# Unit 1's key projection in the first unit's TensorE schedule, with the matching SP transpose order

A Trainium2 kernel in raw Bass, reviewed for correctness before it was run.

## The reference

~~~python
import numpy as np
import jax
import jax.numpy as jnp
def _softmax(x, axis=-1):
    return jax.nn.softmax(x, axis=axis)
def _gelu(x):
    return jax.nn.gelu(x, approximate=True)
def _silu(x):
    return jax.nn.silu(x)
def _sigmoid(x):
    return jax.nn.sigmoid(x)
def _layernorm(x, axis=-1, eps=1e-05):
    m = jnp.mean(x, axis=axis, keepdims=True)
    v = jnp.var(x, axis=axis, keepdims=True)
    return (x - m) / jnp.sqrt(v + eps)
def _scatter_add(tgt, idx, src, axis=0):
    return tgt.at[idx].add(src)
def _segment_sum(src, seg, n):
    return jax.ops.segment_sum(src, seg, n)
kernel_name = 'mk_cond_seq_d2_seqx_r2_87fb6e'
def setup_inputs(seed: int=0):
    np.random.seed(seed)
    _w = jnp.asarray
    def _rec_inputs():
        import jax
        import jax.numpy as jnp
        _rk = jax.random.key(seed)
        x = 7.22e-05 + 1 * jax.random.normal(jax.random.fold_in(_rk, 1), (8, 512, 512), jnp.float32)
        _lenS = 512 - jax.random.randint(jax.random.fold_in(_rk, 7), (8,), 0, max(1, 512 // 4) + 1, jnp.int32)
        _lenS2 = 512 - jax.random.randint(jax.random.fold_in(_rk, 8), (8,), 0, max(1, 512 // 4) + 1, jnp.int32)
        cond_2048 = 0.00782532 + 1.00527 * jax.random.normal(jax.random.fold_in(_rk, 11), (8, 1024), jnp.float32)
        _validS = jnp.arange(512)[None, :] < _lenS[:, None]
        _validS2 = jnp.arange(512)[None, :] < _lenS2[:, None]
        _causal = jnp.tril(jnp.ones((512, 512), dtype=bool))
        mask_BxSx1_fk1 = jnp.where(jnp.ones((8, 512, 1), dtype=bool), 1.0, 0.0).astype(jnp.float32)
        mask_BxS_ik0 = jnp.where(jnp.broadcast_to(_validS[:, :], (8, 512)), 0, 1).astype(jnp.int32)
        return (x, cond_2048, mask_BxSx1_fk1, mask_BxS_ik0)
    x, cond_2048, mask_BxSx1_fk1, mask_BxS_ik0 = _rec_inputs()
    def _L0_cond_setup():
        import jax, jax.numpy as jnp
        import numpy as np
        B, T, D, H, TE = (4, 1024, 512, 8, 1024)
        EPS = 1e-05
        def _ln(x, w, b):
            m = jnp.mean(x, axis=-1, keepdims=True)
            v = jnp.mean((x - m) ** 2, axis=-1, keepdims=True)
            return (x - m) * jax.lax.rsqrt(v + EPS) * w + b
        key = jax.random.key(seed)
        ks = jax.random.split(key, 16)
        s = 0.02
        inp = {'x': jax.random.normal(ks[0], (B, T, D), jnp.float32), 'emb': jax.random.normal(ks[1], (B, TE), jnp.float32), 'src_mask': (jax.random.uniform(ks[2], (B, T, 1)) > 0.2).astype(jnp.float32), 'num_head': H, 'ln_w': jnp.ones((D,), jnp.float32), 'ln_b': jnp.zeros((D,), jnp.float32), 'Wq': jax.random.normal(ks[3], (D, D), jnp.float32) * s, 'bq': jnp.zeros((D,), jnp.float32), 'Wk': jax.random.normal(ks[4], (D, D), jnp.float32) * s, 'bk': jnp.zeros((D,), jnp.float32), 'Wv': jax.random.normal(ks[5], (D, D), jnp.float32) * s, 'bv': jnp.zeros((D,), jnp.float32), 'W_emb': jax.random.normal(ks[6], (TE, 2 * D), jnp.float32) * s, 'b_emb': jnp.zeros((2 * D,), jnp.float32), 'ln2_w': jnp.ones((D,), jnp.float32), 'ln2_b': jnp.zeros((D,), jnp.float32), 'W_out': jax.random.normal(ks[7], (D, D), jnp.float32) * s, 'b_out': jnp.zeros((D,), jnp.float32)}
        return inp
    _L0_cond_all = _L0_cond_setup()
    _L0_cond_in = {k: v for k, v in _L0_cond_all.items() if k in ('ln_w', 'ln_b', 'Wq', 'bq', 'Wk', 'bk', 'Wv', 'bv', 'W_emb', 'b_emb', 'ln2_w', 'ln2_b', 'W_out', 'b_out')}
    del _L0_cond_all
    def _L1_cond_setup():
        import jax, jax.numpy as jnp
        import numpy as np
        H = 16
        LN_EPS = 1e-05
        def _layernorm(x, scale, bias):
            mu = jnp.mean(x, axis=-1, keepdims=True)
            var = jnp.var(x, axis=-1, keepdims=True)
            return (x - mu) * jax.lax.rsqrt(var + LN_EPS) * scale + bias
        key = jax.random.key(seed)
        ks = jax.random.split(key, 8)
        B, T, D, E = (4, 2048, 512, 1024)
        s = 0.02
        return {'x': jax.random.normal(ks[0], (B, T, D), jnp.float32), 'emb': jax.random.normal(ks[1], (B, E), jnp.float32), 'src_mask': jax.random.randint(ks[2], (B, T), 0, 2).astype(jnp.int32), 'norm_scale': jnp.ones((D,), jnp.float32), 'norm_bias': jnp.zeros((D,), jnp.float32), 'Wq': jax.random.normal(ks[3], (D, D), jnp.float32) * s, 'bq': jnp.zeros((D,), jnp.float32), 'Wk': jax.random.normal(ks[4], (D, D), jnp.float32) * s, 'bk': jnp.zeros((D,), jnp.float32), 'Wv': jax.random.normal(ks[5], (D, D), jnp.float32) * s, 'bv': jnp.zeros((D,), jnp.float32), 'film_emb_W': jax.random.normal(ks[6], (E, 2 * D), jnp.float32) * s, 'film_emb_b': jnp.zeros((2 * D,), jnp.float32), 'film_norm_scale': jnp.ones((D,), jnp.float32), 'film_norm_bias': jnp.zeros((D,), jnp.float32), 'film_out_W': jax.random.normal(ks[7], (D, D), jnp.float32) * s, 'film_out_b': jnp.zeros((D,), jnp.float32)}
    _L1_cond_all = _L1_cond_setup()
    _L1_cond_in = {k: v for k, v in _L1_cond_all.items() if k in ('norm_scale', 'norm_bias', 'Wq', 'bq', 'Wk', 'bk', 'Wv', 'bv', 'film_emb_W', 'film_emb_b', 'film_norm_scale', 'film_norm_bias', 'film_out_W', 'film_out_b')}
    del _L1_cond_all
    return {'x': x, 'cond_2048': cond_2048, 'mask_BxSx1_fk1': mask_BxSx1_fk1, 'mask_BxS_ik0': mask_BxS_ik0, 'L0_cond_ln_w': _L0_cond_in['ln_w'], 'L0_cond_ln_b': _L0_cond_in['ln_b'], 'L0_cond_Wq': _L0_cond_in['Wq'], 'L0_cond_bq': _L0_cond_in['bq'], 'L0_cond_Wk': _L0_cond_in['Wk'], 'L0_cond_bk': _L0_cond_in['bk'], 'L0_cond_Wv': _L0_cond_in['Wv'], 'L0_cond_bv': _L0_cond_in['bv'], 'L0_cond_W_emb': _L0_cond_in['W_emb'], 'L0_cond_b_emb': _L0_cond_in['b_emb'], 'L0_cond_ln2_w': _L0_cond_in['ln2_w'], 'L0_cond_ln2_b': _L0_cond_in['ln2_b'], 'L0_cond_W_out': _L0_cond_in['W_out'], 'L0_cond_b_out': _L0_cond_in['b_out'], 'L1_cond_norm_scale': _L1_cond_in['norm_scale'], 'L1_cond_norm_bias': _L1_cond_in['norm_bias'], 'L1_cond_Wq': _L1_cond_in['Wq'], 'L1_cond_bq': _L1_cond_in['bq'], 'L1_cond_Wk': _L1_cond_in['Wk'], 'L1_cond_bk': _L1_cond_in['bk'], 'L1_cond_Wv': _L1_cond_in['Wv'], 'L1_cond_bv': _L1_cond_in['bv'], 'L1_cond_film_emb_W': _L1_cond_in['film_emb_W'], 'L1_cond_film_emb_b': _L1_cond_in['film_emb_b'], 'L1_cond_film_norm_scale': _L1_cond_in['film_norm_scale'], 'L1_cond_film_norm_bias': _L1_cond_in['film_norm_bias'], 'L1_cond_film_out_W': _L1_cond_in['film_out_W'], 'L1_cond_film_out_b': _L1_cond_in['film_out_b']}
def reference(x, cond_2048, mask_BxSx1_fk1, mask_BxS_ik0, L0_cond_ln_w, L0_cond_ln_b, L0_cond_Wq, L0_cond_bq, L0_cond_Wk, L0_cond_bk, L0_cond_Wv, L0_cond_bv, L0_cond_W_emb, L0_cond_b_emb, L0_cond_ln2_w, L0_cond_ln2_b, L0_cond_W_out, L0_cond_b_out, L1_cond_norm_scale, L1_cond_norm_bias, L1_cond_Wq, L1_cond_bq, L1_cond_Wk, L1_cond_bk, L1_cond_Wv, L1_cond_bv, L1_cond_film_emb_W, L1_cond_film_emb_b, L1_cond_film_norm_scale, L1_cond_film_norm_bias, L1_cond_film_out_W, L1_cond_film_out_b):
    import jax
    import jax.numpy as jnp
    def _L0_cond_ref(x, emb, src_mask, num_head, ln_w, ln_b, Wq, bq, Wk, bk, Wv, bv, W_emb, b_emb, ln2_w, ln2_b, W_out, b_out):
        import jax, jax.numpy as jnp
        import numpy as np
        B, T, D, H, TE = (4, 1024, 512, 8, 1024)
        EPS = 1e-05
        def _ln(x, w, b):
            m = jnp.mean(x, axis=-1, keepdims=True)
            v = jnp.mean((x - m) ** 2, axis=-1, keepdims=True)
            return (x - m) * jax.lax.rsqrt(v + EPS) * w + b
        b, t, d = x.shape
        h = num_head
        dh = d // h
        xn = _ln(x, ln_w, ln_b)
        q = xn @ Wq + bq
        k = xn @ Wk + bk + (1.0 - src_mask) * -1000000.0
        q = jax.nn.softmax(q.reshape(b, t, h, dh), axis=-1)
        k = jax.nn.softmax(k.reshape(b, t, h, dh), axis=1)
        v = ((xn @ Wv + bv) * src_mask).reshape(b, t, h, dh)
        att = jnp.einsum('bnhd,bnhl->bhdl', k, v)
        y = jnp.einsum('bnhd,bhdl->bnhl', q, att).reshape(b, t, d)
        emb_out = (jax.nn.silu(emb) @ W_emb + b_emb)[:, None, :]
        scale, shift = jnp.split(emb_out, 2, axis=2)
        hh = _ln(y, ln2_w, ln2_b) * (1.0 + scale) + shift
        hh = jax.nn.silu(hh) @ W_out + b_out
        return x + hh
    def _L1_cond_ref(x, emb, src_mask, norm_scale, norm_bias, Wq, bq, Wk, bk, Wv, bv, film_emb_W, film_emb_b, film_norm_scale, film_norm_bias, film_out_W, film_out_b):
        import jax, jax.numpy as jnp
        import numpy as np
        H = 16
        LN_EPS = 1e-05
        def _layernorm(x, scale, bias):
            mu = jnp.mean(x, axis=-1, keepdims=True)
            var = jnp.var(x, axis=-1, keepdims=True)
            return (x - mu) * jax.lax.rsqrt(var + LN_EPS) * scale + bias
        B, T, D = x.shape
        dh = D // H
        xn = _layernorm(x, norm_scale, norm_bias)
        q = xn @ Wq + bq
        k = xn @ Wk + bk
        v = xn @ Wv + bv
        mask = (src_mask == 1)[:, :, None]
        k = jnp.where(mask, -jnp.inf, k)
        v = jnp.where(mask, 0.0, v)
        q = q.reshape(B, T, H, dh).transpose(0, 2, 1, 3)
        k = k.reshape(B, T, H, dh).transpose(0, 2, 1, 3)
        v = v.reshape(B, T, H, dh).transpose(0, 2, 1, 3)
        q = jax.nn.softmax(q, axis=-1)
        k = jax.nn.softmax(k, axis=2)
        attn = jnp.einsum('bhse,bhsd->bhed', k, v)
        y = jnp.einsum('bhtd,bhed->bhte', q, attn)
        y = y.transpose(0, 2, 1, 3).reshape(B, T, D)
        emb_out = jax.nn.silu(emb) @ film_emb_W + film_emb_b
        scale, shift = jnp.split(emb_out, 2, axis=-1)
        h = _layernorm(y, film_norm_scale, film_norm_bias) * (1.0 + scale[:, None, :]) + shift[:, None, :]
        h = jax.nn.silu(h) @ film_out_W + film_out_b
        return x + h
    x = _L0_cond_ref(x, cond_2048, mask_BxSx1_fk1, 8, L0_cond_ln_w, L0_cond_ln_b, L0_cond_Wq, L0_cond_bq, L0_cond_Wk, L0_cond_bk, L0_cond_Wv, L0_cond_bv, L0_cond_W_emb, L0_cond_b_emb, L0_cond_ln2_w, L0_cond_ln2_b, L0_cond_W_out, L0_cond_b_out)
    x = _L1_cond_ref(x, cond_2048, mask_BxS_ik0, L1_cond_norm_scale, L1_cond_norm_bias, L1_cond_Wq, L1_cond_bq, L1_cond_Wk, L1_cond_bk, L1_cond_Wv, L1_cond_bv, L1_cond_film_emb_W, L1_cond_film_emb_b, L1_cond_film_norm_scale, L1_cond_film_norm_bias, L1_cond_film_out_W, L1_cond_film_out_b)
    return x
_drawn_inputs = setup_inputs
def setup_inputs(seed=0):
    import zlib
    import numpy as np
    out = dict(_drawn_inputs(seed))
    spreads = {'L0_cond_ln_w': (1.0, 0.6),
     'L0_cond_ln_b': (0.0, 0.1),
     'L0_cond_bq': (0.0, 0.8),
     'L0_cond_bk': (0.0, 2.0),
     'L0_cond_bv': (0.0, 0.1),
     'L0_cond_b_emb': (0.0, 0.1),
     'L0_cond_ln2_w': (1.0, 0.2),
     'L0_cond_ln2_b': (0.0, 0.1),
     'L0_cond_b_out': (0.0, 0.1),
     'L1_cond_norm_scale': (1.0, 0.2),
     'L1_cond_norm_bias': (0.0, 0.1),
     'L1_cond_bq': (0.0, 0.296),
     'L1_cond_bk': (0.0, 2.0),
     'L1_cond_bv': (0.0, 0.1),
     'L1_cond_film_emb_b': (0.0, 0.1),
     'L1_cond_film_norm_scale': (1.0, 0.2),
     'L1_cond_film_norm_bias': (0.0, 0.305),
     'L1_cond_film_out_b': (0.0, 0.1)}
    factors = {'L0_cond_Wq': 8.0, 'L0_cond_Wk': 8.0}
    for name, (base, spread) in spreads.items():
        noise = np.random.default_rng([zlib.crc32(name.encode()), seed]).standard_normal(out[name].shape)
        drawn = base * np.exp(spread * noise) if base else spread * noise
        out[name] = jnp.asarray(drawn.astype(out[name].dtype))
    for name, factor in factors.items():
        out[name] = (out[name] * factor).astype(out[name].dtype)
    return out
~~~

## The kernel before

This version passed the check below.

Parts that the change does not touch are left out, as marked.

~~~python
from contextlib import ExitStack
import concourse.bass as bass
from concourse import mybir
P = 128
LAYERS = 2
B, S, D, E = 8, 512, 512, 1024
T = S // P
C = D // P
KE = E // P
UNITS = LAYERS * B
LAST = UNITS - 1
HEADS = (8, 16)
EPS = 1e-5
RING = 6
HALF = P // 2
UP = 2.0**13
X_UP = 2.0**11
NORM_MAX = float(D) ** 0.5 * 1.001
ONE = 2.0**15
LN_ONE = 10.397207708399179
MASK_ADD = 1e6
MASKED_OUT = -3e38
EXP_BITS = 0x7F800000
TINY = 2.0**-38
# ... lines 25 to 27 left out
ALU = mybir.AluOpType
ACT = mybir.ActivationFunctionType
AX_X = mybir.AxisListType.X
LN_W, LN_B, B_K, LN2_W, LN2_B, B_EMB = 0, 4, 8, 12, 16, 20
COLS = 28
V_BOUND, FILM = 4, 5
XR = 4
K_, V_, Q_, O_ = range(4)
PREPARED = ((K_, Q_, V_, O_), (K_, V_, Q_, O_))
Q_FIRST = (0, LAST)
PREP = 3
def layer_of(u):
    return u // B
def tiles_of(name, unit, which=range(4)):
# ... lines 42 to 54 left out
BANKS = {"K": (0, 1, 2, 3), "first": (4, 5, 0, 1), "second": (2, 3, 4, 5), "O": (2, 3, 0, 1), "Y": (2, 3, 4, 5), "next": (0, 1, 0, 1), "last": (2, 3, 4, 5)}
# ... lines 56 to 65 left out
PLACES = [place for u in range(UNITS + 1) for place in order(u)]
# ... lines 67 to 76 left out
def build(nc, x_d, emb_d, mask0_d, mask1_d, w_d, bias_d, wemb_d, cols_d, ident_d, blocks_d, out_d):
    with ExitStack() as ctx:
        def sb(name, shape, dt):
            return ctx.enter_context(nc.sbuf_tensor("sb_" + name, shape, dt))
        def sem(name):
            return ctx.enter_context(nc.semaphore(name))
# ... lines 83 to 158 left out
        ring_banks = ctx.enter_context(nc.psum_tensor("ring", [P, RING, 512], F32))
        ring = [ring_banks[:, i, :] for i in range(RING)]
        att_ps = ctx.enter_context(nc.psum_tensor("att_ps", [P, C, P], F32))
        film_ps = ctx.enter_context(nc.psum_tensor("film_ps", [P, 512], F32))
        film_d = nc.dram_tensor("film_rows", (LAYERS, B, 2, D), F32, kind="Internal").ap()
        mask_d = nc.dram_tensor("mask_terms", (LAYERS, B, S), F32, kind="Internal").ap()
        def bank(name, i, unit):
            return ring[bank_of(name, i, unit)]
        def y_at(t):
# ... lines 168 to 185 left out
        htok_f32 = htok[:].rearrange("p n t d -> p (n t d)").bitcast(F32).rearrange("p (t d) -> p t d", t=T)
        xt_hi, xt_lo = xt_parts[:, 0], xt_parts[:, 1]
        ht_hi, ht_lo = ht_parts[:, 0], ht_parts[:, 1]
        ht_f32 = ht_parts[:].rearrange("p n t c m -> p (n t c m)").bitcast(F32).rearrange("p (t d) -> p t d", t=T)
# ... lines 190 to 192 left out
        emb, emb_half, emb_tanh = (flat(att)[:, i * KE * B:(i + 1) * KE * B].rearrange("p (k b) -> p k b", k=KE) for i in range(3))
        film_part = [slice(c * 32, c * 32 + 32) for c in range(C)]
        def v_of(u):
            return {0: ht_f32, LAST: tok_f32.rearrange("p (t d) -> p t d", t=T)}.get(u, v_or_q)
# ... lines 197 to 205 left out
        def xt(u, t):
            return x[:, u % XR * T + t, :]
        w_hi = ([w[:] for w in w_hi0], [w_hi1[:, m] for m in range(3)] + [w_hi0[K_][:]])
        w_lo = ([w[:] for w in w_lo0], [w_lo1[:, m] for m in range(3)] + [w_lo0[K_][:]])
        stages = ((w_stage, v_parts, kt_or_y, w_stage), (w_stage, wemb, w_stage, wemb))
        film_w = [w[:].rearrange("p m c n -> p (m c n)").bitcast(F32).rearrange("p (k n) -> p k n", k=KE - 2) for w in (w_hi1, w_lo1)]
# ... lines 212 to 260 left out
        xh_ready, xp_hi_ready, xp_lo_ready = sem("xh_ready"), sem("xp_hi_ready"), sem("xp_lo_ready")
        x0_hi_ready, x0_lo_ready, xt_hi_ready, xt_lo_ready = sem("x0_hi_ready"), sem("x0_lo_ready"), sem("xt_hi_ready"), sem("xt_lo_ready")
        y_stats_ready, y_mv_ready, y_var_ready, y_rstd_ready = (
            sem("y_stats_ready"), sem("y_mv_ready"), sem("y_var_ready"), sem("y_rstd_ready"))
# ... lines 265 to 277 left out
        def freed_by(stage, unit):
            if stage == "V":
                return v_lo_ready if layer_of(unit) else v_biased
            return {"K": k_masked, "Q": q_exp, "O": x_new, "Y": y_scaled}[stage]
        block = ctx.enter_context(nc.Block())
# ... lines 283 to 285 left out
        def _(sp):
            def load_mask(u):
                if u == 1:
                    sp.wait_ge(mask_stored, 32)
                else:
                    sp.wait_ge(k_masked, 4 * (u - 1))
                sp.dma_start(mask_add[:, u % 2, :], mask_d[layer_of(u), u % B:u % B + 1, :].broadcast_to([P, S])).then_inc(mask_loaded, 16)
            def load_w(layer, m):
                if m == O_:
# ... lines 295 to 302 left out
                    return
                sp.dma_start(stages[layer][m][:], w_d[layer][m].rearrange("(c p) n -> p c n", p=P)).then_inc(w_loaded[m], 16)
            def load_row(dst, src, loaded):
                sp.dma_start(dst, src.rearrange("(a d) -> a d", a=1).broadcast_to([P, D])).then_inc(loaded, 16)
            def load_film_w(layer, half):
                rows = wemb_d[layer].rearrange("(k p) n -> p k n", p=P)[:, :, half * D:half * D + D]
                sp.dma_start(film_w[half], rows[:, 0:KE - 2, :]).then_inc(film_w_loaded[layer][half], 16)
                sp.dma_start(wemb[:, 2 * half:2 * half + 2, :], rows[:, KE - 2:KE, :]).then_inc(film_w_loaded[layer][half], 16)
            def load_x(u):
                src = x_d[u] if u < B else out_d[u - B]
                sp.dma_start(xu(u), src.rearrange("(t p) d -> p t d", p=P)).then_inc(x_loaded[u % XR], 16)
            def load_rows(u):
                layer = layer_of(u)
                sp.wait_ge(film_stored, 64 * (layer + 1))
                sp.dma_start(rows_now[:], film_d[layer, u % B:u % B + 1].broadcast_to([P, 2, D])).then_inc(rows_loaded, 16)
            def store_table(layer):
                sp.wait_ge(film_ready, layer + 1)
                for c in range(C):
                    rows = film_part[c].start
                    out = film_d[layer].rearrange("b n (j c e) -> c b n j e", j=2, c=C)[c]
                    sp.dma_start(out, film[rows:rows + B].rearrange("b n (j e) -> b n j e", j=2)).then_inc(film_stored, 16)
            def turn(out, source, ready, value, turned):
                sp.wait_ge(ready, value)
                sp.sem_inc(turn_allowed, 1)
                sp.dma_start_transpose(out, source).then_inc(turned, 16)
            def blocks_of(out):
                return out.rearrange("p (n m) -> p n m", m=P)
            def turn_h(u):
                if u == 1:
                    sp.wait_ge(v_lo_ready, 4)
                else:
                    sp.wait_ge(done["O"], 4 * (u - 1))
                sp.wait_ge(h_lo_ready, 4 * u)
                turn(ht_hi.rearrange("p t c m -> p (t c) m"), flat_h[0], h_hi_ready, 4 * u, ht_hi_ready)
                turn(ht_lo.rearrange("p t c m -> p (t c) m"), flat_h[1], h_lo_ready, 4 * u, ht_lo_ready)
            def turn_k(u):
                if u == 0:
                    sp.wait_ge(q0_ready, 1)
                turn(blocks_of(kt_hi), kq_hi[:], k_hi_ready, 4 * (u + 1), kt_hi_ready)
                turn(blocks_of(kt_lo), k_lo, k_lo_ready, 4 * (u + 1), kt_lo_ready)
            def turn_x(u, j):
                sp.wait_ge(done["V" if u in Q_FIRST else "Q"], 4 * u + 2 * j + 2)
                for out, source, ready, turned in ((xt_hi, flat_x[0], xp_hi_ready, xt_hi_ready), (xt_lo, flat_x[1], xp_lo_ready, xt_lo_ready)):
                    turn(out[:, 2 * j:2 * j + 2].rearrange("p t c m -> p (t c) m"), source[:, 2 * j * D:2 * (j + 1) * D],
                         ready, 4 * u + 2 * j + 2, turned)
            def turn_q(u):
                sp.wait_ge(kt_hi_ready, 16 * (u + 1))
                sp.wait_ge(kt_lo_ready, 16 * (u + 1))
                turn(blocks_of(qt_hi), kq_hi[:], q_hi_ready, 4 * (u + 1), qt_hi_ready)
                turn(blocks_of(qt_lo), q_lo, q_lo_ready, 4 * (u + 1), qt_lo_ready)
            def first_step():
                load_x(2)
                load_mask(1)
                turn_k(0)
                turn_x(0, 0)
                turn_q(0)
                turn_x(0, 1)
            def step(u):
                if u == 1:
                    store_table(0)
                    load_x(3)
                    sp.dma_start(v_column[:], bias_d[1][0].rearrange("(c p) -> p c", p=P), allow_slow_non_contiguous=True).then_inc(v_column_loaded, 16)
                    for dst, src in zip((bias_q[1], bias_o[1]), bias_d[1][1:]):
                        load_row(dst[:], src, row_bias_loaded[1])
                elif u < LAST - 1:
                    sp.wait_ge(out_stored, 16 * (u - 1))
                    load_x(u + 2)
                if u == 4:
                    store_table(1)
                if u < LAST:
                    load_mask(u + 1)
                if u == PREP - 1:
                    sp.wait_ge(o0_ready, 1)
                    load_w(1, K_)
                elif u == PREP:
                    sp.wait_ge(film_half, 4)
                    load_w(1, V_)
                elif u == PREP + 2:
                    sp.wait_ge(w_ready[1], 1)
                    load_w(1, Q_)
                elif u == PREP + 3:
                    sp.wait_ge(w_ready[1], 2)
                    load_w(1, O_)
                turn_k(u)
                turn_h(u)
# ... lines 388 to 416 left out
            for unit, tiles, new, count in ((LAST - 1, (0, 1), x_new, 4 * LAST - 2), (LAST - 1, (2, 3), x_added, 2), (LAST, (0,), x_added, 3),
                                            (LAST, (1,), x_added, 4), (LAST, (2,), x_new, 4 * LAST - 1), (LAST, (3,), x_new, 4 * LAST)):
                lo, hi = tiles[0], tiles[-1] + 1
                sp.wait_ge(new, count)
                sp.dma_start(out_d[unit % B, lo * P:hi * P, :].rearrange("(t p) d -> p t d", p=P), xu(unit)[:, lo:hi, :]).then_inc(out_stored, 16)
            sp.wait_ge(out_stored, 16 * (UNITS - 2 + 6))
        @block.tensor
        def _(pe):
            def take_bank(name, i, unit):
                users = previous_users((name, i, unit))
                for stage, n, owner in users:
# ... lines 428 to 432 left out
                elif unit == 0 and name == "Q":
                    pe.wait_ge(shift_folded, folded(0, Q_))
                return bank(name, i, unit)
            def product(out, pairs, at=()):
                for n, (lhs, rhs) in enumerate(pairs):
                    for place, other in at:
                        if n == place:
                            other()
                    last = nc.tensor.matmul(out, lhs, rhs, start=(n == 0), stop=(n == len(pairs) - 1))
                return last
            def split_pairs(lhs_hi, lhs_lo, rhs_hi, rhs_lo):
                return [p for c in range(C) for p in ((lhs_hi(c), rhs_hi(c)), (lhs_hi(c), rhs_lo(c)), (lhs_lo(c), rhs_hi(c)))]
            def first_keys():
                hi, lo = w_hi[0][K_], w_lo[0][K_]
                outs = []
                for i in range(C):
                    outs.append(take_bank("K", i, 0).rearrange("p (t m) -> p t m", t=T))
                    for c in range(C):
                        if i == 0:
                            pe.wait_ge(w_hi_ready, c + 1)
                            pe.wait_ge(x0_hi_ready, T)
                        nc.tensor.matmul(outs[i], hi[:, c, i * P:i * P + P], xt_hi[:, :, c, :], start=(c == 0), stop=False)
                shift_parts(0, Q_)
                pe.wait_ge(x0_lo_ready, T)
                for i in range(C):
                    for c in range(C):
                        nc.tensor.matmul(outs[i], hi[:, c, i * P:i * P + P], xt_lo[:, :, c, :], start=False, stop=False)
                    if i == 1:
                        sum_w(0, Q_)
                for i in range(C):
                    for c in range(C):
                        if i == 0:
                            pe.wait_ge(w_ready[0], c + 1)
                        last = nc.tensor.matmul(outs[i], lo[:, c, i * P:i * P + P], xt_hi[:, :, c, :], start=False, stop=(c == C - 1))
                    last.then_inc(done["K"], 1)
                    if i == 1:
                        shift_sums(0, K_)
                shift_sums(0, Q_)
                shift_parts(0, V_)
                sum_w(0, V_)
            def project_keys(u, tiles=range(C), between=lambda i: None):
                hi, lo = w_hi[layer_of(u)][K_], w_lo[layer_of(u)][K_]
                for i in tiles:
                    f = slice(i * P, i * P + P)
                    out = take_bank("K", i, u).rearrange("p (t m) -> p t m", t=T)
                    product(out, split_pairs(lambda c: hi[:, c, f], lambda c: lo[:, c, f],
                                             lambda c: xt_hi[:, :, c, :], lambda c: xt_lo[:, :, c, :])).then_inc(done["K"], 1)
                    between(i)
            def keys_by_halves(u):
                hi, lo = w_hi[layer_of(u)][K_], w_lo[layer_of(u)][K_]
                if u == 1:
                    pe.wait_ge(first_rows_ready, C)
                outs = [take_bank("K", i, u).rearrange("p (t m) -> p t m", t=T) for i in range(2)]
                pe.wait_ge(xt_hi_ready, 32 * u - 16)
                pe.wait_ge(xt_lo_ready, 32 * u - 16)
                for i in range(2):
                    f = slice(i * P, i * P + P)
                    for c in range(C):
                        for n, (w, xs) in enumerate(((hi, xt_hi), (hi, xt_lo), (lo, xt_hi))):
                            nc.tensor.matmul(outs[i][:, 0:2, :], w[:, c, f], xs[:, 0:2, c, :], start=(c == n == 0), stop=False)
                pe.wait_ge(xt_hi_ready, 32 * u)
                for i in range(2):
                    f = slice(i * P, i * P + P)
                    for c in range(C):
                        for w in (hi, lo):
                            nc.tensor.matmul(outs[i][:, 2:4, :], w[:, c, f], xt_hi[:, 2:4, c, :], start=False, stop=False)
                pe.wait_ge(xt_lo_ready, 32 * u)
                for i in range(2):
                    f = slice(i * P, i * P + P)
                    for c in range(C):
                        last = nc.tensor.matmul(outs[i][:, 2:4, :], hi[:, c, f], xt_lo[:, 2:4, c, :], start=False, stop=(c == C - 1))
                    last.then_inc(done["K"], 1)
            def project_tokens(name, unit, m, a_hi, a_lo, tiles=range(T), between=lambda i: None, at=()):
                hi, lo = w_hi[layer_of(unit)][m], w_lo[layer_of(unit)][m]
                for i in tiles:
                    out = take_bank(name, i, unit)
                    product(out, split_pairs(lambda c: a_hi[:, i, c, :], lambda c: a_lo[:, i, c, :],
                                             lambda c: hi[:, c, :], lambda c: lo[:, c, :]), at).then_inc(done[name], 1)
                    between(i)
            def output(unit, tiles=range(T), between=lambda i: None, at=()):
                project_tokens("O", unit, O_, ht_hi, ht_lo, tiles, between, at)
            def ln2_in_rows():
                pe.wait_ge(cols_loaded, 16)
                for layer in range(LAYERS):
                    for n, at in enumerate((LN2_W, LN2_B)):
                        for c in range(C):
                            column = cols[:, layer, at + c:at + c + 1].broadcast_to([P, 32])
                            out = ring[5][film_part[c], (2 * layer + n) * P:(2 * layer + n) * P + P]
                            last = nc.tensor.matmul(out, column, ident[:], start=True, stop=True)
                last.then_inc(ln2_turned, 1)
            def film_product(layer, half):
                if layer:
                    pe.wait_ge(h_ready, 8)
                else:
                    pe.wait_ge(emb_ready, 1)
                pe.wait_ge(film_w_loaded[layer][half], 32)
                out = film_at(half)
                for c in range(C):
                    at = B_EMB + C * half + c
                    nc.tensor.matmul(out[film_part[c], :], cols[:, layer, at:at + 1].broadcast_to([P, 32]), ident[:], start=True, stop=False)
                for k in range(KE):
                    for c in range(C):
                        last = nc.tensor.matmul(out[film_part[c], :], emb_wide[:, k, :], film_w_at(half, k)[:, c * P:c * P + P],
                                                start=False, stop=(k == KE - 1))
                last.then_inc(film_half, 1)
            def bound_film(layer):
                pe.wait_ge(film_peak, layer + 1)
                nc.tensor.matmul(sum_at(FILM), ones[:], peak[:, layer, FILM:FILM + 1], start=True, stop=True).then_inc(film_bounded, 1)
            def first_rows():
                pe.wait_ge(film_ready, 1)
                pe.wait_ge(q_exp, 4)
                for c in range(C):
                    at = c % 2 * 2 * P
                    last = nc.tensor.matmul(ring[c // 2][:, at:at + 2 * P], ident[:, 32 * c:32 * c + 1].broadcast_to([P, P]),
                                            film[:].rearrange("p n e -> p (n e)"), start=True, stop=True)
                last.then_inc(first_rows_spread, 1)
            def sum_w(layer, m):
# ... lines 550 to 552 left out
                if m == V_:
                    nc.tensor.matmul(sum_at(V_BOUND), ones[:], peak[:, layer, V_BOUND:V_BOUND + 1], start=True, stop=True)
                nc.tensor.matmul(sum_at(m), ones[:], peak[:, layer, m:m + 1], start=True, stop=True).then_inc(w_summed, 1)
            def shift_parts(layer, m):
                if m != K_:
# ... lines 558 to 564 left out
                for c in range(C):
                    if (layer, m) == (0, K_):
                        pe.wait_ge(wk_loaded[c], 16)
                    column = cols[:, layer, LN_B + c:LN_B + c + 1].broadcast_to([P, 32])
                    last = nc.tensor.matmul(out[c * 32:c * 32 + 32, :], column, stages[layer][m][:, c, :], start=True, stop=True)
                last.then_inc(shift_part, 1)
            def shift_sums(layer, m):
                pe.wait_ge(shift_copied, folded(layer, m))
                out, rows = shift_at(layer, m), shift_rows(layer, m)
                if (layer, m) in ((0, K_), (1, K_), (1, V_)):
                    for c in range(C):
                        last = nc.tensor.matmul(out[:, c:c + 1], rows[:, c * P:c * P + P], ones[:, 0:1], start=True, stop=True)
                else:
                    last = nc.tensor.matmul(out, ones[:], rows, start=True, stop=True)
                last.then_inc(shift_summed, 1)
            def pairs_of_heads(c, pairs):
                for n, (lhs, rhs) in enumerate(pairs):
                    for j in range(2):
                        g = slice(j * HALF, j * HALF + HALF)
                        last = nc.tensor.matmul(att_ps[g, c, g], lhs[:, g], rhs[:, g], start=(n == 0), stop=(n == len(pairs) - 1))
                return last
            def attention(u):
# ... lines 587 to 591 left out
                for c in range(C):
                    f = slice(c * P, c * P + P)
                    k_parts = (lambda t: tile(kt_hi, c, t), lambda t: tile(kt_lo, c, t))
                    v_parts_t = (lambda t: v_hi[:, t, f], lambda t: v_lo[:, t, f])
                    left, right = (k_parts, v_parts_t) if layer_of(u) == 0 else (v_parts_t, k_parts)
                    last = pairs_of_heads(c, split_pairs(*left, *right))
                last.then_inc(att_summed, 1)
            def first_attention():
                pe.wait_ge(kt_hi_ready, 16)
                pe.wait_ge(kt_lo_ready, 16)
                for tiles in (range(T - 1), (T - 1,)):
                    pe.wait_ge(v_lo_ready, tiles[-1] + 1)
                    for c in range(C):
                        f = slice(c * P, c * P + P)
                        for t in tiles:
                            pairs = ((tile(kt_hi, c, t), v_hi[:, t, f]), (tile(kt_hi, c, t), v_lo[:, t, f]), (tile(kt_lo, c, t), v_hi[:, t, f]))
                            for n, (lhs, rhs) in enumerate(pairs):
                                for j in range(2):
                                    g = slice(j * HALF, j * HALF + HALF)
                                    last = nc.tensor.matmul(att_ps[g, c, g], lhs[:, g], rhs[:, g], start=(c == t == n == 0),
                                                            stop=(c == C - 1 and t == T - 1 and n == 2))
                last.then_inc(att_summed, 1)
            def attend(u):
                pe.wait_ge(qt_hi_ready, 16 * (u + 1))
                if u not in Q_FIRST:
                    pe.wait_ge(att_lo_ready, att_count(u))
                for pair in ((0, 1), (2, 3)):
                    take_bank("Y", pair[0], u)
                    for t in pair:
                        for c in range(C):
                            if u in Q_FIRST and t == 0:
                                pe.wait_ge(att_lo_ready, (att_count(u - 1) if u else 0) + c + 1)
                            for n, part in enumerate((att_hi, att_lo)):
                                for j in range(2):
                                    g = slice(j * HALF, j * HALF + HALF)
                                    nc.tensor.matmul(y_at(t)[:, j, c * HALF:c * HALF + HALF], tile(qt_hi, t, c)[g, :], part[g, c, g],
                                                     start=(t % 2 == c == n == 0), stop=False)
                    if pair[0] == 0:
                        pe.wait_ge(qt_lo_ready, 16 * (u + 1))
                    for t in pair:
                        for c in range(C):
                            for j in range(2):
                                g = slice(j * HALF, j * HALF + HALF)
                                last = nc.tensor.matmul(y_at(t)[:, j, c * HALF:c * HALF + HALF], tile(qt_lo, t, c)[g, :], att_hi[g, c, g],
                                                        start=False, stop=(t == pair[1] and c == C - 1))
                        last.then_inc(done["Y"], 1)
            def first_unit():
                def with_q(i):
                    if i % 2 == 0:
                        film_product(0, i // 2)
                    elif i == 1:
                        shift_sums(0, V_)
                first_keys()
                pe.wait_ge(q0_ready, 1)
                project_tokens("Q", 0, Q_, xt_hi, xt_lo, between=with_q)
                pe.wait_ge(w_ready[0], 8)
                project_tokens("V", 0, V_, xt_hi, xt_lo, (0, 1, 2))
                project_tokens("V", 0, V_, xt_hi, xt_lo, (3,), at=((4, lambda: bound_film(0)),))
                first_rows()
                first_attention()
                attend(0)
                sum_w(0, O_)
            def step(u):
                shifted = PREPARED[1][u - PREP] if PREP <= u < PREP + 3 else None
                def with_q(i):
                    if u == 2 and i < 2:
                        film_product(1, i)
                    if shifted is not None and i == 0:
                        pe.wait_ge(h_ready, 4 * u)
                        shift_parts(1, shifted)
                    elif shifted is not None and i == 2:
                        shift_sums(1, shifted)
                def with_o(i):
                    if u == 2 and i == 3:
                        bound_film(1)
                    if PREP <= u < PREP + 4 and i == 3:
                        sum_w(1, PREPARED[1][u - PREP])
                if u == B:
                    pe.wait_ge(w_ready[1], 1)
                keys_by_halves(u)
                project_keys(u, (2, 3))
                if u == B:
                    pe.wait_ge(w_ready[1], 2)
                project_tokens("V", u, V_, xt_hi, xt_lo)
                if u == B:
                    pe.wait_ge(w_ready[1], 3)
                project_tokens("Q", u, Q_, xt_hi, xt_lo, between=with_q)
                if shifted is not None:
                    pe.wait_ge(shift_folded, folded(1, shifted))
                pe.wait_ge(h_ready, 4 * u)
                attention(u)
                if u == 1:
                    pe.wait_ge(o0_ready, 1)
                if u == B + 1:
                    pe.wait_ge(w_ready[1], 4)
                pe.wait_ge(ht_hi_ready, 16 * u)
                pe.wait_ge(ht_lo_ready, 16 * u)
                output(u - 1, between=with_o)
                attend(u)
            def last_unit(u):
                keys_by_halves(u)
                project_keys(u, (2, 3))
                project_tokens("Q", u, Q_, xt_hi, xt_lo)
                project_tokens("V", u, V_, xt_hi, xt_lo)
                pe.wait_ge(ht_hi_ready, 16 * u)
                pe.wait_ge(ht_lo_ready, 16 * u)
# ... lines 698 to 704 left out
            def turn_h(t):
# ... lines 706 to 712 left out
                for c in range(C):
                    last = nc.tensor.transpose(out[:, c * P:c * P + P], kt_or_y[:, t, c * P:c * P + P], ident[:])
                last.then_inc(h_turned, 1)
            def last_output(t, at=()):
# ... lines 717 to 720 left out
            pe.wait_ge(mask_rows_loaded, 16)
            nc.tensor.transpose(att_ps[:, 0, 0:B * T], mask_rows[0], ident[0:B * T, 0:B * T]).then_inc(mask_turned, 1)
            for t in range(T):
                if t == 2:
# ... lines 725 to 729 left out
                for c in range(C):
                    turned = nc.tensor.transpose(ring[t][:, c * P:c * P + P], k_or_qt[:, t, c * P:c * P + P], ident[:])
                turned.then_inc(x0_turned, 1)
            shift_parts(0, K_)
# ... lines 734 to 743 left out
        def _(dve):
# ... lines 745 to 752 left out
            def power(layer, n, end=None, step=1):
                at = (slice(None), layer, slice(n, n + 1 if end is None else end, step))
                link(nc.vector.tensor_scalar(scale_down[at].bitcast(I32), peak_all[at].bitcast(I32), EXP_BITS, None, ALU.bitwise_and))
                link(nc.vector.tensor_scalar(scale_up[at].bitcast(I32), scale_down[at].bitcast(I32), EXP_BITS, None, ALU.bitwise_xor))
# ... lines 757 to 837 left out
            def first_x_low(t):
                dve.wait_ge(x0_hi_ready, t + 1)
                nc.vector.tensor_tensor(xt_lo[:, t], ring[t].rearrange("p (c m) -> p c m", c=C), xt_hi[:, t], ALU.subtract
                                        ).then_inc(x0_lo_ready, 1)
            def split_low(m):
                for c in range(C):
                    dve.wait_ge(w_hi_ready, 4 * prepared(0, m) - C + c + 1)
                    nc.vector.scalar_tensor_tensor(out=w_lo[0][m][:, c, :], in0=stages[0][m][:, c, :], scalar=ln_up[:, 0, m, c:c + 1],
                                                   in1=w_hi[0][m][:, c, :], op0=ALU.mult, op1=ALU.subtract).then_inc(w_ready[0], 1)
            def rows_of_film(layer):
                dve.wait_ge(film_half, 2 * layer + 2)
# ... lines 849 to 872 left out
            def x_statistics(pair):
                lo, hi = 2 * pair, 2 * pair + 2
                for t in range(lo, hi):
                    dve.wait_ge(x0_loaded[t], 16)
                    nc.vector.bn_stats(x_stats[:, t, :], xt(0, t)).then_inc(x_stats_ready, 1)
                wait_here(x_stats_ready, hi, 4)
                for t in range(lo, hi):
                    nc.vector.bn_aggr(x_mean_var[:, t, :], x_stats[:, t, :]).then_inc(x_mv_ready, 1)
                dve.wait_ge(x_mv_ready, hi)
                nc.vector.tensor_scalar(x_var[:, lo:hi], x_mean_var[:, lo:hi, 1], EPS, X_UP**-2, ALU.add, ALU.mult).then_inc(x_var_ready, 1)
            def x_affine(pair):
                lo, hi = 2 * pair, 2 * pair + 2
# ... lines 885 to 988 left out
            def y_moments(u, tiles):
                lo, hi = tiles[0], tiles[-1] + 1
                wait_here(y_stats_ready, 4 * u + hi, 5)
                for t in tiles:
                    nc.vector.bn_aggr(y_mean_var[:, t, :], y_stats[:, t, :]).then_inc(y_mv_ready, 1)
                dve.wait_ge(y_mv_ready, 4 * u + hi)
                nc.vector.tensor_scalar(y_var[:, lo:hi], y_mean_var[:, lo:hi, 1], EPS, None, ALU.add).then_inc(y_var_ready, 1)
            def centre(unit, t):
                if unit:
# ... lines 998 to 1174 left out
        def _(act):
            def scale_of(layer, m, c):
                return scale_up[:, layer, m:m + 1] if m == O_ else ln_up[:, layer, m, c:c + 1]
            def split_high(m):
                act.wait_ge(w_scale_ready, prepared(0, m))
                for c in range(C):
                    nc.scalar.activation(w_hi[0][m][:, c, :], stages[0][m][:, c, :], ACT.Copy, scale=scale_of(0, m, c)).then_inc(w_hi_ready, 1)
            def scale_and_split(layer, m):
                act.wait_ge(w_scale_ready, prepared(layer, m))
# ... lines 1184 to 1194 left out
            def high_weight(layer, m, n, c):
                act.wait_ge(w_scaled, n + c + 1)
                nc.scalar.copy(w_hi[layer][m][:, c, :], stages[layer][m][:, c, :]).then_inc(w_hi_ready, 1)
            def copy_shift(layer, m):
                act.wait_ge(shift_part, folded(layer, m))
# ... lines 1200 to 1225 left out
            def normalise(unit):
                act.wait_ge(x_affine_ready, unit + 2)
                if unit > 1:
                    act.wait_ge(q_lo_ready, 4 * (unit - 1))
                    act.wait_ge(q_summed, 4 * (unit - 1))
                    act.wait_ge(xt_hi_ready, 32 * (unit - 1))
                else:
                    act.wait_ge(x_squared, 4)
# ... lines 1234 to 1277 left out
            def high_values(u, tiles):
# ... lines 1279 to 1281 left out
                if u == LAST:
                    act.wait_ge(xt_hi_ready, 32 * LAST)
                    act.wait_ge(xt_lo_ready, 32 * LAST)
                for t in tiles:
                    if u == LAST and t < 2:
# ... lines 1287 to 1301 left out
            def exponent_of_queries(u, t):
# ... lines 1303 to 1305 left out
                elif u:
                    act.wait_ge(v_lo_ready, 4 * u + t + 1)
                nc.scalar.activation(q[:, t, :], bank("Q", t, u), ACT.Exp, bias=ln_one[:]).then_inc(q_exp, 1)
            def halve_queries(u, t):
                if t == 0:
# ... lines 1311 to 1406 left out
            def scale_output(unit, t, n):
# ... lines 1408 to 1411 left out
                layer = layer_of(unit)
                nc.scalar.activation(v_or_q[:, n, :], bank("O", t, unit), ACT.Copy, scale=down_o[:, layer:layer + 1]).then_inc(o_scaled, 1)
            def last_high_h(t):
                act.wait_ge(h_turned, t + 1)
# ... lines 1416 to 1424 left out
            for pair in range(2):
# ... lines 1426 to 1429 left out
                for t in range(2 * pair, 2 * pair + 2):
                    act.wait_ge(x0_turned, t + 1)
                    nc.scalar.copy(xt_hi[:, t], ring[t].rearrange("p (c m) -> p c m", c=C)).then_inc(x0_hi_ready, 1)
            act.wait_ge(ln2_turned, 1)
            nc.scalar.copy(ln2_rows[:].rearrange("p l n e -> p (l n e)"), ring[5]).then_inc(ln2_ready, 1)
# ... lines 1435 to 1455 left out
        def _(pool):
# ... lines 1457 to 1502 left out
            def low_x(unit, t):
                if t == 0:
                    pool.wait_ge(xt_lo_ready, 32 * (unit - 1))
                pool.wait_ge(xp_hi_ready, 4 * (unit - 1) + t + 1)
                nc.gpsimd.tensor_tensor(xp_lo[:, t, :], xh_of(unit)[:, t, :], xp_hi[:, t, :], ALU.subtract).then_inc(xp_lo_ready, 1)
# ... lines 1508 to 1598 left out
_W = (("L0_cond_Wk", "L0_cond_Wv", "L0_cond_Wq", "L0_cond_W_out"),
      ("L1_cond_Wk", "L1_cond_Wv", "L1_cond_Wq", "L1_cond_film_out_W"))
_ROWS = (("L0_cond_bv", "L0_cond_bq", "L0_cond_b_out"),
         ("L1_cond_bv", "L1_cond_bq", "L1_cond_film_out_b"))
_WEMB = ("L0_cond_W_emb", "L1_cond_film_emb_W")
_COLS = (("L0_cond_ln_w", "L0_cond_ln_b", "L0_cond_bk", "L0_cond_ln2_w", "L0_cond_ln2_b", "L0_cond_b_emb"),
         ("L1_cond_norm_scale", "L1_cond_norm_bias", "L1_cond_bk", "L1_cond_film_norm_scale",
          "L1_cond_film_norm_bias", "L1_cond_film_emb_b"))
def kernel(**inputs):
# ... lines 1608 to 1628 left out
    ap = {k[3:]: nc.dram_tensor(k, v.shape, mybir.dt.from_np(v.dtype), kind="ExternalInput").ap() for k, v in arrays.items()}
    out = nc.dram_tensor("out_0", (B, S, D), F32, kind="ExternalOutput").ap()
# ... lines 1631 to 1636 left out
~~~

## The change

TensorE has idle time between `first_attention()` and `attend(0)`, while the other engines turn the attention matrix into its high and low parts. The change fills it with the first-half matmuls of key tile 0 of unit 1, which need only the first two transposed token tiles of x. `keys_by_halves` is split so that one tile's first half can be issued alone, and later units keep their old matmul order. SP now lets the first half's transposes land before it issues the second half's, so the earlier wait on `xt_hi_ready` and `xt_lo_ready` has one meaning.

~~~diff
--- before.py
+++ after.py
@@ -341,8 +341,11 @@
                 turn(blocks_of(kt_hi), kq_hi[:], k_hi_ready, 4 * (u + 1), kt_hi_ready)
                 turn(blocks_of(kt_lo), k_lo, k_lo_ready, 4 * (u + 1), kt_lo_ready)
             def turn_x(u, j):
                 sp.wait_ge(done["V" if u in Q_FIRST else "Q"], 4 * u + 2 * j + 2)
+                if (u, j) == (0, 1):
+                    sp.wait_ge(xt_hi_ready, 16)
+                    sp.wait_ge(xt_lo_ready, 16)
                 for out, source, ready, turned in ((xt_hi, flat_x[0], xp_hi_ready, xt_hi_ready), (xt_lo, flat_x[1], xp_lo_ready, xt_lo_ready)):
                     turn(out[:, 2 * j:2 * j + 2].rearrange("p t c m -> p (t c) m"), source[:, 2 * j * D:2 * (j + 1) * D],
                          ready, 4 * u + 2 * j + 2, turned)
             def turn_q(u):
@@ -477,20 +480,25 @@
                     out = take_bank("K", i, u).rearrange("p (t m) -> p t m", t=T)
                     product(out, split_pairs(lambda c: hi[:, c, f], lambda c: lo[:, c, f],
                                              lambda c: xt_hi[:, :, c, :], lambda c: xt_lo[:, :, c, :])).then_inc(done["K"], 1)
                     between(i)
-            def keys_by_halves(u):
+            def keys_of_first_half(u, i):
                 hi, lo = w_hi[layer_of(u)][K_], w_lo[layer_of(u)][K_]
                 if u == 1:
                     pe.wait_ge(first_rows_ready, C)
-                outs = [take_bank("K", i, u).rearrange("p (t m) -> p t m", t=T) for i in range(2)]
+                out = take_bank("K", i, u).rearrange("p (t m) -> p t m", t=T)
                 pe.wait_ge(xt_hi_ready, 32 * u - 16)
                 pe.wait_ge(xt_lo_ready, 32 * u - 16)
-                for i in range(2):
-                    f = slice(i * P, i * P + P)
-                    for c in range(C):
-                        for n, (w, xs) in enumerate(((hi, xt_hi), (hi, xt_lo), (lo, xt_hi))):
-                            nc.tensor.matmul(outs[i][:, 0:2, :], w[:, c, f], xs[:, 0:2, c, :], start=(c == n == 0), stop=False)
+                f = slice(i * P, i * P + P)
+                for c in range(C):
+                    for n, (w, xs) in enumerate(((hi, xt_hi), (hi, xt_lo), (lo, xt_hi))):
+                        nc.tensor.matmul(out[:, 0:2, :], w[:, c, f], xs[:, 0:2, c, :], start=(c == n == 0), stop=False)
+            def keys_by_halves(u):
+                hi, lo = w_hi[layer_of(u)][K_], w_lo[layer_of(u)][K_]
+                outs = [bank("K", i, u).rearrange("p (t m) -> p t m", t=T) for i in range(2)]
+                if u > 1:
+                    keys_of_first_half(u, 0)
+                keys_of_first_half(u, 1)
                 pe.wait_ge(xt_hi_ready, 32 * u)
                 for i in range(2):
                     f = slice(i * P, i * P + P)
                     for c in range(C):
@@ -648,8 +656,9 @@
                 project_tokens("V", 0, V_, xt_hi, xt_lo, (0, 1, 2))
                 project_tokens("V", 0, V_, xt_hi, xt_lo, (3,), at=((4, lambda: bound_film(0)),))
                 first_rows()
                 first_attention()
+                keys_of_first_half(1, 0)
                 attend(0)
                 sum_w(0, O_)
             def step(u):
                 shifted = PREPARED[1][u - PREP] if PREP <= u < PREP + 3 else None
~~~

## The check

The check is the build for the chip, then a run in the instruction-level simulator with its race detector on. The run must end, and the outputs must be finite and agree with the reference within bounds. The ways it can end:

A. it passes
B. a data race: two accesses to the same memory (SBUF, PSUM or DRAM) that nothing orders, a PSUM bank conflict among them
C. a semaphore race: a wait that different increments can meet, or an increment or clear that is not ordered with a wait and can change what the wait sees
D. deadlock or hang: instructions wait on each other for ever, whether the build finds the cycle, the simulator stops, or the run times out
E. NaN or inf turns up in an output or on the way
F. wrong values: finite, but they differ from the reference by more than the check allows
G. a read of memory that was never written or still holds another tile's data, or an access out of bounds
H. the build refuses the kernel: no space, an operand or instruction that the hardware rules do not allow, or a check of the builder such as low-precision accumulation
I. the chip stops the program with an error

## The review, before the run

**Transposed x and its semaphores.** `keys_of_first_half(1, 0)` waits for `xt_hi_ready` and `xt_lo_ready` at 32·1−16 = 16. Each `turn_x` call adds 16 to each semaphore, so 16 should mean `turn_x(0, 0)`.

Before the change, TensorE reached this wait after `attend(0)`, which waits on `qt_hi_ready` and `qt_lo_ready`. The q transposes are issued after `turn_x(0, 0)`. Now the wait comes earlier, and `turn_x(0, 1)` could have mixed its increments into the 16. The Trainium skill's page "DMA: Bandwidth & Descriptors" warns of exactly this for two DMAs in flight on one semaphore. The new SP waits at 16 for `(u, j) == (0, 1)` close it, because the second pair is issued only after the first has landed. For u > 1, `attend(u-1)` still precedes the wait, as before.

The new reads take `xs[:, 0:2, c, :]`, while `turn_x(0, 1)` writes tiles 2:4. `turn_x(1, 0)` waits for `done["Q"]` at 6, which follows the unit 1 keys in TensorE order. Safe.

**Deadlock through SP.** The new SP waits need only transposes that SP has already issued. TensorE's new wait needs `turn_x(0, 0)`: `done["V"]` ≥ 2 and two tiles each of `xp_hi_ready` and `xp_lo_ready`. SP must already pass these before `turn_q(0)`, and `attend(0)` needs `turn_q(0)`. No new cycle arises here.

**Deadlock through `first_rows_ready`.** `pe.wait_ge(first_rows_ready, C)` now stands before `attend(0)`. If the engine that evacuates `first_rows` did so after an instruction that waits for `done["Y"]` of unit 0, TensorE would hang. That consumer is not shown. The inputs of `first_rows` (`film_ready`, `q_exp` at 4) are ready before `attend(0)`, and it is issued before `first_attention`. Evacuation ahead of any Y-dependent work is therefore the natural order. This is the place that deserves the least trust.

**PSUM bank 0.** K tile 0 uses ring[0]. Its preceding users are Q tile 2 of unit 0 (`"first": (4, 5, 0, 1)`) and then `first_rows`, which fills ring[0] and ring[1]. `take_bank` should cover the first through `q_exp`, and `first_rows` itself waits for `q_exp` at 4. All four row reads are covered by the wait for C. `attend(0)` uses banks 2 to 5, so the groups do not share a bank.

**The group left open.** Bank 0 stays open across `attend(0)` and `sum_w(0, O_)`. By the skill's "PSUM — Partial Sum Buffer", a start in the same bank would clear the open group's written bits. `first_keys` already calls `sum_w(0, Q_)` while ring[0..3] are open, so the sums evidently live outside those banks. `sum_at(O_)` is not shown but very likely sits with them.

The second half's first write to columns 2:4 uses `start=False`. It overwrites correctly, because the first half's start cleared the bits of the whole bank.

**Counts.** First-half matmuls carry no increment. `done["K"]` still rises once per tile, in the last loop of `keys_by_halves` and in `project_keys`. Unit 1 runs tile 0 once in `first_unit` and tile 1 in `step(1)`. For u > 1 both tiles run inside `keys_by_halves`, as the `if u > 1` guard shows. No half is dropped or repeated.

**`bank` in place of `take_bank` for `outs`.** This only forms an address. Each bank is still taken in `keys_of_first_half` before its first write. For u > 1, tile 1's bank is now taken after tile 0's matmuls, still before its own.

**Operands and numerics.** `w_hi[0][K_]` and `w_lo[0][K_]` have been complete since unit 0's keys. Shapes, slices and the accumulation order within each bank are unchanged, so values should be the same. No allocation is added and every matmul keeps its operand form.

Chances: A 82%, B 4%, C 4%, D 6%, E 0.5%, F 2%, G 0.5%, H 0.5%, I 0.5%.

Forecast: A.

## The result

The version passed the check. It also gave the right result on a Trainium2 chip.

## An earlier try

An earlier version of this change failed with a semaphore race:

~~~text
SemaphoreRace: PE (I-1244) waits for semaphore $208 xt_hi_ready >= 16, which can be met by SP (I-91) (incremented it to 16) and also by SP (I-106) (incremented it to 32): on hardware the wait may pass after either.
~~~

From that version to this one:

~~~diff
--- before.py
+++ after.py
@@ -336,18 +336,21 @@
                 turn(ht_hi.rearrange("p t c m -> p (t c) m"), flat_h[0], h_hi_ready, 4 * u, ht_hi_ready)
                 turn(ht_lo.rearrange("p t c m -> p (t c) m"), flat_h[1], h_lo_ready, 4 * u, ht_lo_ready)
             def turn_k(u):
                 if u == 0:
                     sp.wait_ge(q0_ready, 1)
                 turn(blocks_of(kt_hi), kq_hi[:], k_hi_ready, 4 * (u + 1), kt_hi_ready)
                 turn(blocks_of(kt_lo), k_lo, k_lo_ready, 4 * (u + 1), kt_lo_ready)
             def turn_x(u, j):
                 sp.wait_ge(done["V" if u in Q_FIRST else "Q"], 4 * u + 2 * j + 2)
+                if (u, j) == (0, 1):
+                    sp.wait_ge(xt_hi_ready, 16)
+                    sp.wait_ge(xt_lo_ready, 16)
                 for out, source, ready, turned in ((xt_hi, flat_x[0], xp_hi_ready, xt_hi_ready), (xt_lo, flat_x[1], xp_lo_ready, xt_lo_ready)):
                     turn(out[:, 2 * j:2 * j + 2].rearrange("p t c m -> p (t c) m"), source[:, 2 * j * D:2 * (j + 1) * D],
                          ready, 4 * u + 2 * j + 2, turned)
             def turn_q(u):
                 sp.wait_ge(kt_hi_ready, 16 * (u + 1))
                 sp.wait_ge(kt_lo_ready, 16 * (u + 1))
                 turn(blocks_of(qt_hi), kq_hi[:], q_hi_ready, 4 * (u + 1), qt_hi_ready)
                 turn(blocks_of(qt_lo), q_lo, q_lo_ready, 4 * (u + 1), qt_lo_ready)
             def first_step():
@@ -488,19 +491,19 @@
                 f = slice(i * P, i * P + P)
                 for c in range(C):
                     for n, (w, xs) in enumerate(((hi, xt_hi), (hi, xt_lo), (lo, xt_hi))):
                         nc.tensor.matmul(out[:, 0:2, :], w[:, c, f], xs[:, 0:2, c, :], start=(c == n == 0), stop=False)
             def keys_by_halves(u):
                 hi, lo = w_hi[layer_of(u)][K_], w_lo[layer_of(u)][K_]
                 outs = [bank("K", i, u).rearrange("p (t m) -> p t m", t=T) for i in range(2)]
                 if u > 1:
                     keys_of_first_half(u, 0)
-                    keys_of_first_half(u, 1)
+                keys_of_first_half(u, 1)
                 pe.wait_ge(xt_hi_ready, 32 * u)
                 for i in range(2):
                     f = slice(i * P, i * P + P)
                     for c in range(C):
                         for w in (hi, lo):
                             nc.tensor.matmul(outs[i][:, 2:4, :], w[:, c, f], xt_hi[:, 2:4, c, :], start=False, stop=False)
                 pe.wait_ge(xt_lo_ready, 32 * u)
                 for i in range(2):
                     f = slice(i * P, i * P + P)
@@ -649,19 +652,18 @@
                 first_keys()
                 pe.wait_ge(q0_ready, 1)
                 project_tokens("Q", 0, Q_, xt_hi, xt_lo, between=with_q)
                 pe.wait_ge(w_ready[0], 8)
                 project_tokens("V", 0, V_, xt_hi, xt_lo, (0, 1, 2))
                 project_tokens("V", 0, V_, xt_hi, xt_lo, (3,), at=((4, lambda: bound_film(0)),))
                 first_rows()
                 first_attention()
                 keys_of_first_half(1, 0)
-                keys_of_first_half(1, 1)
                 attend(0)
                 sum_w(0, O_)
             def step(u):
                 shifted = PREPARED[1][u - PREP] if PREP <= u < PREP + 3 else None
                 def with_q(i):
                     if u == 2 and i < 2:
                         film_product(1, i)
                     if shifted is not None and i == 0:
                         pe.wait_ge(h_ready, 4 * u)
~~~

## Which parts matter

Each of these was run through the same check:

- the change without its part at lines 345 to 345 (from `for out, source, ready, turned in ((xt_hi, flat_x[0], xp_hi_ready, xt_`) of the kernel before: failed with a semaphore race ("SemaphoreRace: PE (I-1244) waits for semaphore $208 xt_hi_ready >= 16, which can be met by SP (I-91) (incremented it to 16) and also by SP (I-106) (incremented it to 32): on hardware the wait may pass after either.")

## Why

The place that decides is the pair of SP waits under `if (u, j) == (0, 1):`. In the code shown, `xt_hi_ready` and `xt_lo_ready` rise only through `turn_x`, by 16 a call. In `first_step` the order is `turn_x(0, 0)`, `turn_q(0)`, `turn_x(0, 1)`, so the first call takes each semaphore to 16 and the second to 32.

TensorE now waits for 32·1−16 = 16 ahead of `attend(0)`. By then all four V tiles of unit 0 have been issued, so `done["V"]` can reach 4 and let SP go on to `turn_x(0, 1)`. With both transposes in flight, 16 does not say which one has landed.

The runs settle this. The change without these waits failed with "PE (I-1244) waits for semaphore $208 xt_hi_ready >= 16, which can be met by SP (I-91) (incremented it to 16) and also by SP (I-106) (incremented it to 32)". By the counts, the increment to 16 belongs to `turn_x(0, 0)` and the one to 32 to `turn_x(0, 1)`.

The earlier try also lacked the waits and moved tile 1 forward as well; it gave the same message. That run with the waits left out kept tile 1 in `step(1)`, so tile 1's place does not cause the race. With the waits, SP issues the second pair only after the first has landed, and 16 has one meaning.

The SP waits add no cycle. SP issued the transposes it waits for earlier in its own order, and `turn` waits for their sources before issuing them. TensorE's early wait needs `turn_x(0, 0)`, which SP passes before `turn_q(0)`, and `attend(0)` needs that anyway.

The moved `pe.wait_ge(first_rows_ready, C)` needs an increment whose code is left out. The run ended, so nothing there depends on `attend(0)`. The wait also protects ring[0]: `first_rows` fills ring[0] and ring[1], and key tile 0 then starts a group in ring[0]. Dropping it could let the keys overwrite rows not yet read, unless lines left out of `take_bank` order them (not run).

`BANKS` gives K tile 0 bank 0 and Y banks 2 to 5, so `attend(0)` does not write the waiting tile. Key tile 2 or 3 in the same place would meet Y's banks 2 and 3 (not run).

The first half does twelve matmuls for columns 0:2: four values of `c` times three products. Those columns are then complete. The second half writes only columns 2:4 with `start=False`, and the first half's start left the bits there clear.

For unit 1, tile 0 is issued in `first_unit` and tile 1 in `step(1)`, because `keys_of_first_half(u, 1)` stands outside `if u > 1:`. Putting that call under the guard while `first_unit` issued only tile 0 would leave columns 0:2 of bank 1 without keys (not run). After unit 0, `done["K"]` still rises four times a unit: twice in `keys_by_halves` and twice in `project_keys(u, (2, 3))`.

Two things are not settled. The same wait for 16 passed in the old place, after `attend(0)`, without the SP waits; the issue order of the transposes alone does not prove that the first had landed by then. For u > 1 the waits at 32u−16 have no added SP wait and passed, but part of SP's step is left out, so their full order cannot be read here.

## On a chip

This version also gave the right result on a Trainium2 chip, but such a run shows only the timings it met, and so does not by itself prove an order. The Trainium skill's page "DMA: Bandwidth & Descriptors" supports the concern: two DMAs in flight on one semaphore can together fill a count before the first has fully landed, and stale partitions were seen on trn2 that way.

## The review in hindsight

The review was right, and the step that decided it was "`turn_x(0, 1)` could have mixed its increments into the 16", closed by the new SP waits. The run without those waits failed on exactly that point. It also named `first_rows_ready` as the doubtful place and argued correctly from the position of `first_rows` before `attend(0)`.

One step was weaker than written. The worry over "The group left open" rested on the cleared bits, but columns 0:2 are finished after the first half, and columns 2:4 have clear bits anyway, so the cleared bits alone would change no key. Another start in bank 0 would still do harm through the columns it writes: in 0:2 it would replace finished keys, and in 2:4 it would set bits, so that the second half would add to what it left.

## What to carry to other kernels

When a wait is moved earlier on one engine, list every increment of its semaphore that can land before the wait passes at the new place, not only the one it is meant for. If two DMAs share a semaphore, both can be in flight when a consumer waits for the first one's count, and nothing else shows the consumer that the first has landed, one cure is to make the issuing engine wait for that count before it issues the second; another is to give each its own semaphore. An unchanged threshold is no proof: here the same value of 16 passed after `attend(0)` and raced before it until the SP waits were added.
